# A change to a kernel

A Trainium2 kernel in Tile for eight cores. Each change is traced through the code before it is run; then its result is given, and at the end why.

## The inputs

From the reference program:

~~~python
kernel_name = 'mk_macaron_d1_jaxref_r8_ae60fc'
_drawn_inputs = setup_float32
def setup_float32(seed: int=0):
    np.random.seed(seed)
    _w = jnp.asarray
    def _L0_attn_setup():
        import jax, jax.numpy as jnp
        import numpy as np
        DIM = 128
        DIM_HEAD = 16
        HEADS = 8
        EPS = 1e-05
        def rms_norm(x, gamma):
            n = jnp.sqrt(jnp.sum(x * x, axis=-1, keepdims=True))
            return gamma * (x / jnp.maximum(n, 1e-12)) * x.shape[-1] ** 0.5
        def second_taylor_expansion(x):
            d = x.shape[-1]
            x0 = jnp.ones(x.shape[:-1] + (1,), dtype=x.dtype)
            x2 = jnp.einsum('...i,...j->...ij', x, x) * 0.5 ** 0.5
            x2 = x2.reshape(x.shape[:-1] + (d * d,))
            return jnp.concatenate([x0, x, x2], axis=-1)
        key = jax.random.key(0)
        ks = jax.random.split(key, 4)
        b, n = (4, 1024)
        dim_inner = DIM_HEAD * HEADS
        x = jax.random.normal(ks[0], (b, n, DIM), dtype=jnp.float32)
        gamma = jnp.ones((DIM,), dtype=jnp.float32)
        w_q = jax.random.normal(ks[1], (DIM, dim_inner), dtype=jnp.float32) * DIM ** (-0.5)
        w_kv = jax.random.normal(ks[2], (DIM, dim_inner * 2), dtype=jnp.float32) * DIM ** (-0.5)
        w_out = jax.random.normal(ks[3], (dim_inner, DIM), dtype=jnp.float32) * dim_inner ** (-0.5)
        return {'x': x, 'gamma': gamma, 'w_q': w_q, 'w_kv': w_kv, 'w_out': w_out}
    _L0_attn_in = _L0_attn_setup()
    def _L0_ffn_setup():
        import jax, jax.numpy as jnp
        import numpy as np
        D, H, O, E, TOPK = (128, 512, 128, 8, 2)
        B, L = (2, 256)
        ROUTE_SCALE = 1.0
        key = jax.random.key(0)
        ks = jax.random.split(key, 7)
        gb = float(np.sqrt(6.0 / (E + D)))
        return {'x': jax.random.normal(ks[0], (B, L, D), dtype=jnp.float32), 'gate_w': jax.random.uniform(ks[1], (E, D), jnp.float32, -gb, gb), 'gate_b': jnp.zeros((E,), jnp.float32), 'w1': jax.random.normal(ks[2], (E, D, H), jnp.float32) * 0.02, 'b1': jnp.zeros((E, H), jnp.float32), 'w2': jax.random.normal(ks[3], (E, H, O), jnp.float32) * 0.02, 'b2': jnp.zeros((E, O), jnp.float32)}
    _L0_ffn_in = _L0_ffn_setup()
    _d = {'L0_attn_x': _L0_attn_in['x'], 'L0_attn_gamma': _L0_attn_in['gamma'], 'L0_attn_w_q': _L0_attn_in['w_q'], 'L0_attn_w_kv': _L0_attn_in['w_kv'], 'L0_attn_w_out': _L0_attn_in['w_out'], 'L0_ffn_gate_w': _L0_ffn_in['gate_w'], 'L0_ffn_gate_b': _L0_ffn_in['gate_b'], 'L0_ffn_w1': _L0_ffn_in['w1'], 'L0_ffn_b1': _L0_ffn_in['b1'], 'L0_ffn_w2': _L0_ffn_in['w2'], 'L0_ffn_b2': _L0_ffn_in['b2']}
    _x0 = _d['L0_attn_x']
    _d['L0_attn_x'] = jax.random.normal(jax.random.fold_in(jax.random.key(0), 1), (8, 512, 128), dtype=_x0.dtype)
    del _x0
    return _d
def setup_float32(seed=0):
    import zlib
    import numpy as np
    out = dict(_drawn_inputs(seed))
    spreads = {'L0_attn_gamma': (1.0, 0.2),
     'L0_ffn_gate_b': (0.0, 0.8),
     'L0_ffn_b1': (0.0, 0.49),
     'L0_ffn_b2': (0.0, 0.1)}
    factors = {}
    for name, (base, spread) in spreads.items():
        noise = np.random.default_rng([zlib.crc32(name.encode()), seed]).standard_normal(out[name].shape)
        drawn = base * np.exp(spread * noise) if base else spread * noise
        out[name] = jnp.asarray(drawn.astype(out[name].dtype))
    for name, factor in factors.items():
        out[name] = (out[name] * factor).astype(out[name].dtype)
    return out
def setup_inputs():
    return {k: jnp.asarray(v).astype(jnp.bfloat16) for k, v in setup_float32(0).items()}
~~~

## The kernel

This version passes the check below. Parts that the changes do not touch are left out, as marked.

~~~python
import ml_dtypes
import numpy as np
import concourse.bass as bass
import concourse.tile as tile
from concourse import mybir
from concourse.ap import AP
BF = mybir.dt.bfloat16
F32 = mybir.dt.float32
ALU = mybir.AluOpType
ACTF = mybir.ActivationFunctionType
AX = mybir.AxisListType
ET = mybir.EngineType
E, D, H, O = 8, 128, 512, 128
NH, DH, NR = 8, 16, 9
C = 4
VW = DH + 1
NT, TR = 2, 64
TH = NH // NT
SW = TH * VW
NF = NR + 2
FOLD = (3, 4, 6, 7)
PARTS = ((6, 7, 8, NR, NR + 1), (0, 1, 2, 3, 4, 5))
def input_shard_spec():
    return {"L0_attn_x": (("core_a", "core_b", "hbm"), None, None)}
def _consts():
    ident = np.eye(128, dtype=np.float32)
# ... lines 27 to 31 left out
        mask[h * DH:(h + 1) * DH, :, h % TH, :] = 1.0 / 32.0
    mask[:, NR - 1] *= 0.5
    mask[:, NR] *= 8.0
    mask[:, NR + 1] = 1.0 / TR
    a = np.concatenate([ident, drop, mask.reshape(128, -1)], axis=1)
    return a.astype(ml_dtypes.bfloat16)
class Bank:
    def __init__(self, cls):
        self.cls, self.left, self.bank, self.writers, self.placed = cls, 0, None, [], None
        self.end = 0
        self.width = NT if cls == "o" else 1
    def f32(self, lo, hi, parts=128):
        return self.bank[0:parts, lo:hi]
    def bf(self, lo, hi, parts=128):
        return self.bank[0:parts, lo // 2:(hi + 1) // 2].bitcast(BF)
class Op:
    __slots__ = ("alts", "fn", "preds", "succs", "prio", "banks", "npred", "ends", "seq")
class Plan:
    CAPS = {"h": 4, "y": 3, "m": 3, "s": 2, "o": 2}
    def __init__(self):
        self.ops, self.writers = [], {}
        self.seq = 0
    def op(self, alts, fn, r=(), w=(), pw=(), pr=(), prio=None, bump=0):
        o = Op()
        o.alts, o.fn, o.succs = alts, fn, []
        o.banks = list(dict.fromkeys([*pw, *pr]))
        preds = []
        for k in r:
            preds += self.writers.get(k, [])
        for b in pr:
            preds += b.writers
        o.preds = list(dict.fromkeys(preds))
        for k in w:
            self.writers.setdefault(k, []).append(o)
        for b in pw:
            b.writers.append(o)
        for b in o.banks:
            b.left += 1
        self.seq += 1
        o.seq = self.seq
        o.prio = (self.seq if prio is None else prio) - bump
        o.npred = len(o.preds)
        for p in o.preds:
            p.succs.append(o)
        self.ops.append(o)
        return o
    @staticmethod
    def lat(a, b):
        if a == b:
            return {"PE": 0, "DVE": 125, "ACT": 140, "POOL": 105}.get(a, 60)
        if a == "DMA":
            return 0
        if a == "PE":
            return 205
        return 175 if b == "PE" else 145
    @staticmethod
    def rate(t):
        return 0.834 if t < 13650 else 0.4155 if t < 17070 else 0.5157
    def cost(self, eng, c, t):
        if eng != "PE":
            return c
        return c[1] * self.rate(t)
    @staticmethod
    def spots(bank_at, width):
        return [(max(bank_at[j] for j in range(i, i + width)), -i) for i in range(0, 8, width) if all(j in bank_at for j in range(i, i + width))]
    def run(self, t0, banks, psum):
        free = {"PE": t0, "DVE": t0, "ACT": t0, "POOL": 12500, "SP": t0}
        used = {k: 0 for k in self.CAPS}
        bank_at = {i: t0 for i in range(len(banks))}
        self.held = {i: [] for i in range(8)}
        ready, order = [], []
        for o in self.ops:
            if o.npred == 0:
                ready.append(o)
        while ready:
            cands = []
            for o in ready:
                new = [b for b in o.banks if b.bank is None]
                if new:
                    if used[new[0].cls] >= self.CAPS[new[0].cls]:
                        continue
                    spots = self.spots(bank_at, new[0].width)
                    if not spots:
                        continue
                    bt = min(spots)[0]
                for eng, (c, pen) in o.alts.items():
                    s = free.get(eng, t0)
                    for p in o.preds:
                        s = max(s, p.ends[1] + self.lat(p.ends[0], eng))
                    if new:
                        s = max(s, bt)
                    cands.append((s, pen, self.cost(eng, c, s), o, eng, c, new))
            best = None
            for s, pen, cc, o, eng, c, new in cands:
                k = s + pen
                for s2, pen2, _, o2, eng2, _, _ in cands:
                    if eng2 == eng and s < s2 + pen2 < s + 0.7 * cc and o2.prio < o.prio - 100 and len(o2.alts) == 1:
                        k = max(k, s2 + 1)
                if best is None or k < best[0][0] - 40 or (k <= best[0][0] + 40 and o.prio < best[0][1]):
                    best = ((k, o.prio), o, eng, c, s, new)
            if best is None:
                raise RuntimeError("plan deadlock")
            _, o, eng, c, s, new = best
            for b in new:
                _, i = min(self.spots(bank_at, b.width))
                i = -i
                for j in range(i, i + b.width):
                    del bank_at[j]
                b.since = s
                b.bank, b.placed = banks[i] if b.width == 1 else psum[:, i:i + b.width, :], i
                used[b.cls] += 1
            e = s + self.cost(eng, c, s)
            if eng != "DMA":
                free[eng] = e
            o.ends = (eng, e)
            order.append((s, len(order), o, eng))
            for b in o.banks:
                b.left -= 1
                b.end = max(b.end, e)
                if b.left == 0:
                    for j in range(b.placed, b.placed + b.width):
                        bank_at[j] = b.end + 190
                        self.held[j].append((b.since, b.end + 190))
                    used[b.cls] -= 1
            ready.remove(o)
            for q in o.succs:
                q.npred -= 1
                if q.npred == 0:
                    ready.append(q)
        order.sort(key=lambda v: (v[0], v[1]))
        return order
    def fillers(self, order, t0, until, make):
        pe = [(s, o.ends[1]) for s, _, o, eng in order if eng == "PE"]
        extra, t = [], t0
        for s, e in pe:
            if t >= until:
                break
            dur = 3 + 512 * self.rate(t)
            n = int((s - t - 60) / dur)
            if n > 0:
                idle = [i for i in range(8) if all(b <= t or a >= s for a, b in self.held[i])]
                if idle:
                    for j in range(n):
                        extra.append((t + j * dur, -1, make(idle[-1]), "PE"))
            t = max(t, e)
        return sorted(order + extra, key=lambda v: (v[0], v[1]))
def kernel(tc, ins, outs):
    nc = tc.nc
# ... lines 180 to 189 left out
    P = Plan()
    V = {"DVE": nc.vector, "POOL": nc.gpsimd, "ACT": nc.scalar}
    with tc.sbuf_pool(name="w", bufs=1) as wp, tc.psum_pool(name="ps", bufs=1) as pp:
        psum = pp.tile([128, 8, 512], F32, name="psum")
        banks = [psum[:, i, :] for i in range(8)]
        def sb(name, shape, dt=BF):
            return wp.tile(shape, dt, name=name)
# ... lines 197 to 220 left out
        vext = sb("vext", [128, C, NH, VW])
# ... lines 222 to 230 left out
        qT = sb("qT", [128, C, 128])
        kext = sb("kext", [128, C, NH, 2 * DH])
        klin = sb("klin", [128, C, NH, DH])
        phik = sb("phik", [128, C, NR, 128])
        phiq = sb("phiq", [128, C, NR, 128])
        sm_ = sb("smask", [128, NF, SW])
        s0 = sb("s0", [1, 1])
        on = sb("on", [128, C, NH, DH])
        oT = sb("oT", [128, C, 128])
        every = [sb("every01", [128, 8, 2, D])] + [sb(f"every{c}", [64, 8, 2 * D]) for c in (2, 3)]
        gbf = [sb(f"gbf{j}", [128, 2, 128]) for j in range(4)]
        nc.vector.memset(gw_sb[:], 0.0)
        nc.vector.memset(b2_sb[:], 0.0)
        for t in gbf:
            nc.gpsimd.memset(t[:], 0.0)
        nc.scalar.preload_act_table_set("natural_log_exp_and_others")
        w1v = w1[:, :, :].rearrange("e d h -> d e h")
        w2v = w2[:, :, :].rearrange("e (p k) o -> p e k o", k=4)
        def dma(q, dst, src, key, at):
            q.dma_start(out=dst, in_=src)
            P.op({"DMA": (0, 0)}, None, w=[key]).prio = at
            arrive[key] = at
        arrive = {}
        def loads(q, *items):
            for dst, src, key, at in items:
                dma(q, dst, src, key, at)
        parts = (slice(0, 1), slice(1, 3), slice(3, 5), slice(5, 8))
        w1l = [(w1r[:, sl, :], w1v[:, sl, :], f"w1r{i}", (12250, 13400, 15400, 18150)[i]) for i, sl in enumerate(parts)]
        w2l = [(w2_sb[:, sl], w2v[:, sl], f"w2{i}", (13800, 14600, 16950, 20050)[i]) for i, sl in enumerate(parts)]
        w1bl = {i: (w1b[0:127, 2 * i - 4:2 * i - 2, :], w1[e0:e0 + 2, D - 1, :].rearrange("(a e) h -> a e h", a=1).to_broadcast([127, 2, H]), f"w1b{i}", at) for i, e0, at in ((2, 3, 16150), (3, 6, 18900))}
        dma(nc.gpsimd, gw_sb[0:E, :], gw[:, :], "gw", 13400)
        loads(nc.sync, (x0[:, 0:2, :], x_in[:, 0:256, :].rearrange("b (p c) d -> p (b c) d", c=2), "x0a", 11020),
              (x0[:, 2:4, :], x_in[:, 256:512, :].rearrange("b (c p) d -> p (b c) d", c=2), "x0b", 11200),
              (w1_sb[127:128, :, :], b1[:, :].rearrange("(a e) h -> a e h", a=1), "b1", 11400), w2l[0], w1l[2], w1bl[2], w2l[2], w1l[3], w1bl[3], w2l[3])
        for c in range(C):
            P.writers[f"x0.{c}"] = P.writers["x0a" if c < 2 else "x0b"]
        dma(nc.gpsimd, gwT[127:128, 0, :], gb[:].rearrange("(a e) -> a e", a=1), "gb", 14300)
        loads(nc.scalar, (ca[:], ca_d[:, 0:256], "ca", 11350), w1l[0], w1l[1], w2l[1])
# ... lines 269 to 275 left out
        def grp_of(e):
            return 0 if e < 1 else 1 if e < 3 else 2 if e < 5 else 3
# ... lines 278 to 283 left out
        nc.gpsimd.memset(vext[:, :, :, DH:VW], 1.0)
        def pe(n, cols, fn, **k):
            P.op({"PE": ((n, cols), 0)}, lambda eng: fn(), **k)
        def dve(cost, fn, **k):
            P.op({"DVE": (cost, 0)}, lambda eng: fn(), **k)
        def act(cost, fn, **k):
            P.op({"ACT": (cost, 0)}, lambda eng: fn(), **k)
        def pool(cost, fn, **k):
            P.op({"POOL": (cost, 0)}, lambda eng: fn(), **k)
        def copy(eng, dst, src):
            if eng == "ACT":
                nc.scalar.copy(dst, src)
            else:
                V[eng].tensor_copy(dst, src)
        def stats(name, x, c):
            st, mv = sb(f"st{name}{c}", [128, 6], F32), sb(f"mv{name}{c}", [128, 2], F32)
            dve(202, lambda: nc.vector.bn_stats(st[:], x[:, c, :]), r=[f"{name}.{c}"], w=[f"st{name}{c}"])
            dve(75, lambda: nc.vector.bn_aggr(mv[:], st[:]), r=[f"st{name}{c}"], w=[f"mv{name}{c}"])
            return mv
        def transpose_to(src, srck, dst, dstk, c):
            b = Bank("m")
            pe(1, 128, lambda: nc.tensor.transpose(b.bf(0, 128), src, ident), r=[srck, "ca"], pw=[b])
            P.op({"DVE": (131, 0), "ACT": (158, 60)}, lambda eng: copy(eng, dst, b.bf(0, 128)), pr=[b], w=[dstk])
        def ln_ffn(i, xname, x, c):
            mv = stats(xname, x, c)
            rs = sb(f"rs{i}{c}", [128, 1], F32)
            act(188, lambda: nc.scalar.activation(rs[:], mv[:, 1:2], ACTF.Ln, bias=eps_t[:]), r=[f"mv{xname}{c}"], w=[f"rsl{i}{c}"])
            act(94, lambda: nc.scalar.activation(rs[:], rs[:], ACTF.Exp, scale=-0.5), r=[f"rsl{i}{c}"], w=[f"rs{i}{c}"])
            xn = xn_f[i]
            dve(256 if i else 223, lambda: nc.vector.tensor_scalar(xn[:, c, 0:D - 1], x[:, c, 0:D - 1], mv[:, 0:1], rs[:], ALU.subtract, ALU.mult), r=[f"rs{i}{c}", f"mv{xname}{c}"], w=[f"xn{i}{c}"])
            transpose_to(xn[:, c, :], f"xn{i}{c}", xT[i][:, c * 128:(c + 1) * 128], f"xT{i}{c}", c)
        def route(i, xname, x, cs):
            n, c0, c1 = len(cs), cs[0], cs[-1] + 1
            u = f"{i}{c0}"
            pl = Bank("m")
            def mm():
                for j, c in enumerate(cs):
                    o = pl.f32(j * E, (j + 1) * E)
                    xt = xT[i][:, c * 128:(c + 1) * 128]
                    nc.tensor.matmul(o, lhsT=xt, rhs=gwT[:, 0, :], start=True, stop=False)
                    nc.tensor.matmul(o, lhsT=xt, rhs=gwT[:, 1, :], start=False, stop=True)
            pe(2 * n, 60 * n, mm, r=[f"xT{i}{c}" for c in cs] + ["gwT", "gb"], pw=[pl])
            lg, t8, ex, em = (sb(f"{nm}{u}", [128, n, E], F32) for nm in ("lg", "t8", "ex", "em"))
            sm, gb_ = sb(f"sm{u}", [128, n, 1], F32), gbf[(c0 // 2 if i == 0 else c0)]
            dve(75, lambda: nc.vector.tensor_copy(lg[:], pl.f32(0, n * E).rearrange("p (n e) -> p n e", n=n)), pr=[pl], w=["lg" + u])
            def mx():
                for j in range(n):
                    nc.vector.max(t8[:, j, :], lg[:, j, :])
            dve(75 * n, mx, r=["lg" + u], w=["t8" + u])
            dve(75, lambda: nc.vector.tensor_tensor(ex[:], lg[:], t8[:, :, 0:1].to_broadcast([128, n, E]), ALU.subtract), r=["t8" + u], w=["exa" + u])
            act(105, lambda: nc.scalar.activation(ex[:], ex[:], ACTF.Exp), r=["exa" + u], w=["ex" + u])
            dve(75, lambda: nc.vector.tensor_tensor(em[:], lg[:], t8[:, :, 1:2].to_broadcast([128, n, E]), ALU.is_ge), r=["t8" + u], w=["ema" + u])
            dve(75, lambda: nc.vector.reduce_sum(sm[:, :, 0], ex[:], AX.X), r=["ex" + u], w=["sma" + u])
            dve(75, lambda: nc.vector.scalar_tensor_tensor(em[:], em[:], 0.5, ex[:], ALU.mult, ALU.mult), r=["ema" + u, "ex" + u], w=["em" + u])
            dve(75, lambda: nc.vector.reciprocal(sm[:], sm[:]), r=["sma" + u], w=["sm" + u])
            dve(75, lambda: nc.vector.tensor_tensor(gb_[:, 0:n, 0:E], em[:], sm[:].to_broadcast([128, n, E]), ALU.mult), r=["em" + u, "sm" + u], w=["gbf" + u])
            dve(75, lambda: nc.vector.tensor_tensor(g[i][:, c0:c1, :], em[:], sm[:].to_broadcast([128, n, E]), ALU.mult), r=["em" + u, "sm" + u], w=["g" + u])
            gT = sb(f"gT{u}", [128, n, 128])
            ptg, pb = Bank("m"), Bank("m")
            def tg():
                for j in range(n):
                    nc.tensor.transpose(ptg.bf(j * 128, (j + 1) * 128), gb_[:, j, :], ident)
            pe(n, 128 * n, tg, r=["gbf" + u, "ca"], pw=[ptg])
            dve(75 + 66 * n, lambda: nc.vector.tensor_copy(gT[:], ptg.bf(0, n * 128).rearrange("p (n t) -> p n t", n=n)), pr=[ptg], w=["gT" + u])
            def bb():
                for j in range(n):
                    nc.tensor.matmul(pb.f32(j * 128, (j + 1) * 128), lhsT=gT[:, j, :], rhs=b2_sb[:], start=True, stop=True)
            pe(n, 128 * n, bb, r=["gT" + u, "b2"], pw=[pb])
            dve(80 + 133 * n, lambda: nc.vector.tensor_tensor(acc[i][:, c0:c1, :], pb.f32(0, n * 128).rearrange("p (n o) -> p n o", n=n), x[:, c0:c1, :], ALU.add), pr=[pb], r=[f"{xname}.{c}" for c in cs], w=[f"acc{i}{c}" for c in cs])
            for c in cs:
                P.writers[f"g{i}{c}"] = P.writers["g" + u]
        def unit(i, c, e, ybank, j):
# ... lines 356 to 358 left out
            def l1():
                for k in range(4):
                    nc.tensor.matmul(hb.f32(k * 128, (k + 1) * 128), lhsT=w1e[:, k, :], rhs=xt, start=True, stop=True)
            pe(4, 512, l1, r=[f"xT{i}{c}", f"w1f{e}", "b1"], pw=[hb])
            h = hT[c][e]
            def relu(eng):
                src = hb.f32(0, 512).rearrange("p (k t) -> p k t", k=4)
                if eng == "ACT":
                    nc.scalar.activation(h[:], src, ACTF.Relu)
                else:
                    nc.vector.tensor_scalar(h[:], src, 0.0, None, ALU.max)
            P.op({"ACT": (478, 0), "DVE": (602, 150)}, relu, pr=[hb], w=[f"h{i}{c}{e}"])
            def l2():
                for k in range(4):
                    nc.tensor.matmul(ybank.f32(j * 128, (j + 1) * 128), lhsT=h[:, k, :], rhs=w2_sb[:, e, k, :], start=(k == 0), stop=(k == 3))
            pe(4, 512, l2, r=[f"h{i}{c}{e}", f"w2{grp_of(e)}"], pw=[ybank])
        def gate_pool(i, c, e0, yb, dst, dstk):
            t, a = yg[i][c][e0 // 4], acc[i]
            k = f"{i}{c}"
            u = f"{k}{e0}"
            gg = g[i][:, c, e0:e0 + 4].rearrange("p (e a) -> p e a", a=1).to_broadcast([128, 4, O])
            dve(602, lambda: nc.vector.tensor_tensor(t[:], yb.f32(0, 512).rearrange("p (e o) -> p e o", e=4), gg, ALU.mult), pr=[yb], r=["g" + k], w=["yga" + u])
            pool(623, lambda: nc.gpsimd.tensor_tensor(t[:, 0:2], t[:, 0:2], t[:, 2:4], ALU.add), r=["yga" + u], w=["ygb" + u])
            pool(383, lambda: nc.gpsimd.tensor_tensor(a[:, c, :], a[:, c, :], t[:, 0, :], ALU.add), r=["ygb" + u, "acc" + k], w=["acc" + k])
            pool(383, lambda: nc.gpsimd.tensor_tensor(dst, a[:, c, :], t[:, 1, :], ALU.add), r=["ygb" + u, "acc" + k], w=[dstk])
        def gate_chain(i, c, e, yb, j, dst, dstk):
            a = acc[i]
            k = f"{i}{c}"
            dve(263, lambda: nc.vector.scalar_tensor_tensor(dst, yb.f32(j * 128, (j + 1) * 128), g[i][:, c, e:e + 1], a[:, c, :], ALU.mult, ALU.add), pr=[yb], r=["g" + k, "acc" + k], w=[dstk])
        def ffn(i, cs, xout, name, split):
            e0 = 0
            for n in split:
                ys = {c: Bank("y") for c in cs}
                for j in range(n):
                    for c in cs:
                        unit(i, c, e0 + j, ys[c], j)
                for c in cs:
                    if n == 4 and c != C - 1:
                        fin_ = e0 == 4
                        gate_pool(i, c, e0, ys[c], xout[:, c, :] if fin_ else acc[i][:, c, :], f"{name}.{c}" if fin_ else f"acc{i}{c}")
                    else:
                        for j in range(n):
                            e = e0 + j
                            last = e == E - 1
                            gate_chain(i, c, e, ys[c], j, xout[:, c, :] if last else acc[i][:, c, :], f"{name}.{c}" if last else f"acc{i}{c}")
                e0 += n
        def attn_pre(c, seq_k, seq_q, last):
            P.seq = seq_k
            k = str(c)
            mv = stats("x1", x1, c)
            vv = sb(f"vv{c}", [128, 1], F32)
            xt = xTA[:, c * 128:(c + 1) * 128]
            if last:
                xc, xtc = sb("xc", [128, D]), sb("xtc", [128, 128])
                dve(196, lambda: nc.vector.tensor_scalar(xc[:], x1[:, c, :], mv[:, 0:1], None, ALU.subtract), r=["mvx1" + k], w=["xc" + k])
            dve(75, lambda: nc.vector.tensor_scalar(vv[:], mv[:, 1:2], 1e-29 / 128.0, None, ALU.max), r=["mvx1" + k], w=["vvb" + k])
            act(95, lambda: nc.scalar.activation(vv[:], vv[:], ACTF.Ln, scale=float(2.0 ** 50)), r=["vvb" + k], w=["vvc" + k])
            act(188, lambda: nc.scalar.activation(vv[:], vv[:], ACTF.Exp, scale=-0.5, bias=e50_t[:]), r=["vvc" + k], w=["vv" + k])
            if last:
                transpose_to(xc[:], "xc" + k, xtc[:], "xtc" + k, c)
            else:
                xtc = xTA[:, c * 128:(c + 1) * 128]
                dve(256, lambda: nc.vector.tensor_scalar(xnA[:, c, :], x1[:, c, :], mv[:, 0:1], vv[:], ALU.subtract, ALU.mult), r=["vv" + k], w=["xnA" + k])
                transpose_to(xnA[:, c, :], "xnA" + k, xt, "xTA" + k, c)
            b = Bank("m")
            def kv():
                nc.tensor.matmul(b.f32(0, 256), lhsT=xtc[:], rhs=wkv_g[:, 0:256], start=True, stop=True)
                nc.tensor.matmul(b.f32(384, 512), lhsT=xtc[:], rhs=wkv_g[:, 256:384], start=True, stop=True)
            pe(2, 384, kv, r=["xtc" + k if last else "xTA" + k, "wkv_g", "wkv_h"], pw=[b])
# ... lines 428 to 433 left out
            if last:
                act(357, lambda: nc.scalar.mul(kout, kin(), vv[:]), pr=[b], r=sc, w=["kext" + k])
                dve(202, lambda: nc.vector.tensor_scalar(vext[:, c, :, 0:DH], vin(), vv[:], None, ALU.mult), pr=[b], r=sc, w=["vext" + k])
            else:
                act(270, lambda: nc.scalar.copy(kout, kin()), pr=[b], w=["kext" + k])
                dve(202, lambda: nc.vector.tensor_copy(vext[:, c, :, 0:DH], vin()), pr=[b], w=["vext" + k])
            kc = kext[:, c]
            part = list(kc.ap[0])
            for name, r0, r1 in (("B", 6, NR), ("A", 1, 6)):
                n = r1 - r0
                in0 = AP(kc.tensor, kc.offset, [part, [0, n], [2 * DH, NH], [1, DH]])
                in1 = AP(kc.tensor, kc.offset + r0, [part, [1, n], [2 * DH, NH], [1, DH]])
                dst = phik[:, c, r0:r1].rearrange("p r (h i) -> p r h i", h=NH)
                cost = 70 + 66 * n
                P.op({"DVE": (cost, 0)} if c >= 2 else {"POOL": (90 + 250 * n, 0), "DVE": (cost, 700)}, lambda eng, dst=dst, in0=in0, in1=in1: V[eng].tensor_tensor(dst, in0, in1, ALU.mult), r=["kext" + k], w=[f"phik{name}{k}"])
            if last:
                dve(263, lambda: nc.vector.scalar_tensor_tensor(phk0, k2(), vv[:], kext[:, c, :, 0:DH], ALU.mult, ALU.mult), r=["kext" + k], pr=[b], w=["phikA" + k])
            else:
                dve(208, lambda: nc.vector.tensor_tensor(phk0, k2(), kext[:, c, :, 0:DH], ALU.mult), r=["kext" + k], pr=[b], w=["phikA" + k])
            pool(230, lambda: nc.gpsimd.tensor_copy(klin[:, c], kext[:, c, :, 0:DH]), r=["kext" + k], w=["klin" + k])
            P.seq = seq_q
            if last:
                dve(163, lambda: nc.vector.tensor_scalar(xnA[:, c, :], xc[:], vv[:], None, ALU.mult), r=["vv" + k, "xc" + k], w=["xnA" + k])
                transpose_to(xnA[:, c, :], "xnA" + k, xt, "xTA" + k, c)
            qb = Bank("m")
            pe(1, 128, lambda: nc.tensor.matmul(qb.f32(0, 128), lhsT=wqs[:, 0].rearrange("p h i -> p (h i)"), rhs=xt, start=True, stop=True), r=["xTA" + k, "wqs"], pw=[qb])
            act(158, lambda: nc.scalar.copy(qT[:, c, :], qb.f32(0, 128)), pr=[qb], w=["qT" + k])
            act(158, lambda: nc.scalar.activation(phiq[:, c, 0, :], qb.f32(0, 128), ACTF.Square), pr=[qb], w=["phiq" + k])
            for half in range(2):
                hb = Bank("m")
                def qs(half=half, hb=hb):
                    for r in range(4):
                        nc.tensor.matmul(hb.f32(r * 128, (r + 1) * 128), lhsT=wqs[:, 1 + half * 4 + r].rearrange("p h i -> p (h i)"), rhs=xt, start=True, stop=True)
                pe(4, 512, qs, r=["xTA" + k, "wqs"], pw=[hb])
                act(478, lambda half=half, hb=hb: nc.scalar.activation(phiq[:, c, 1 + half * 4:5 + half * 4, :], hb.f32(0, 512).rearrange("p (r t) -> p r t", r=4), ACTF.Square), pr=[hb], w=["phiq" + k])
        pgt, pg = Bank("m"), Bank("m")
        for c in (0, 1):
            ln_ffn(0, "x0", x0, c)
        pe(1, 128, lambda: nc.tensor.transpose(pgt.bf(0, 128), gw_sb[:], ident), r=["gw", "ca"], pw=[pgt])
        dve(70, lambda: nc.vector.tensor_copy(gw_t[:], pgt.bf(0, E)), pr=[pgt], w=["gw_t"])
        pe(1, 60, lambda: nc.tensor.matmul(pg.f32(0, E), lhsT=drop, rhs=gw_t[:], start=True, stop=True), r=["gw_t", "ca"], pw=[pg])
        dve(70, lambda: nc.vector.tensor_copy(gwT[0:127, 0, :], pg.f32(0, E, 127)), pr=[pg], w=["gwTa"])
        dve(70, lambda: nc.vector.tensor_tensor(gwT[0:127, 1, :], pg.f32(0, E, 127), gwT[0:127, 0, :], ALU.subtract), pr=[pg], r=["gwTa"], w=["gwT"])
        def fold(e):
            if e in FOLD:
                P.op({"DVE": (340, 0), "POOL": (1110, 0)}, lambda eng: V[eng].tensor_tensor(w1_sb[0:127, e, :], w1r[0:127, e, :], w1b[0:127, FOLD.index(e), :], ALU.subtract), r=[f"w1r{grp_of(e)}", f"w1b{grp_of(e)}"], w=[f"w1f{e}"])
                return
            b = Bank("h")
            pe(1, 512, lambda: nc.tensor.matmul(b.f32(0, 512), lhsT=drop, rhs=w1r[:, e, :], start=True, stop=True), r=[f"w1r{grp_of(e)}", "ca"], pw=[b])
            P.op({"ACT": (478, 0), "DVE": (602, 0)}, lambda eng: copy(eng, w1_sb[0:127, e, :], b.f32(0, 512, 127)), pr=[b], w=[f"w1f{e}"])
        fold(0)
        fold(1)
        P.seq += 100
        base = P.seq
        route(0, "x0", x0, (0, 1))
        for e in range(2, E):
            fold(e)
        P.seq = base - 90
        ffn(0, (0, 1), x1, "x1", (4, 4))
        P.seq = base + 300
        for c in (2, 3):
            ln_ffn(0, "x0", x0, c)
        route(0, "x0", x0, (2, 3))
        pool(894, lambda: nc.gpsimd.tensor_scalar(wkv_g[:, 0:256], wkvr[:], gam[:, 0:1], None, ALU.mult), r=["wkvr", "gam"], w=["wkv_g"])
        wk3 = wkv_g[:, 0:128].rearrange("p (h i) -> p h i", h=NH)
        dve(200, lambda: nc.vector.reduce_sum(ksum[:, :, 0], wk3, AX.X), r=["wkv_g"], w=["ksum"])
        dve(230, lambda: nc.vector.scalar_tensor_tensor(wkv_g[:, 256:384].rearrange("p (h i) -> p h i", h=NH), wk3, 2.0, ksum[:].to_broadcast([128, NH, DH]), ALU.mult, ALU.subtract), r=["ksum"], w=["wkv_h"])
        wqa = wqr[:, :, :]
        wpart = list(wqa.ap[0])
        win0 = AP(wqa.tensor, wqa.offset, [wpart, [0, NR - 1], [2 * DH, NH], [1, DH]])
        win1 = AP(wqa.tensor, wqa.offset + 1, [wpart, [1, NR - 1], [2 * DH, NH], [1, DH]])
        pool(500, lambda: nc.gpsimd.tensor_scalar(wqr[:, :, DH:2 * DH], wqr[:, :, 0:DH], gam[:, 0:1], None, ALU.mult), r=["wqr", "gam"], w=["wqg"])
        pool(500, lambda: nc.gpsimd.tensor_copy(wqr[:, :, 0:DH], wqr[:, :, DH:2 * DH]), r=["wqg"], w=["wqr2"])
        pool(300, lambda: nc.gpsimd.tensor_copy(wqs[:, 0], wqr[:, :, 0:DH]), r=["wqr2"], w=["wqs"])
        pool(2300, lambda: nc.gpsimd.tensor_tensor(wqs[:, 1:NR], win0, win1, ALU.add), r=["wqr2"], w=["wqs"])
        P.seq = base + 400
        ffn(0, (2,), x1, "x1", (4, 4))
        P.seq = base + 450
        ffn(0, (3,), x1, "x1", (2, 2, 2, 1, 1))
        attn_pre(0, base + 520, base + 900, False)
        attn_pre(1, base + 540, base + 920, False)
        attn_pre(2, base + 560, base + 940, False)
        attn_pre(3, base - 100, base + 700, True)
        P.seq = base + 800
        vx = [vext[:, c].rearrange("p h e -> p (h e)") for c in range(C)]
        sbk = [Bank("s"), Bank("s")]
        def state(c):
            def st(fs, bk):
                for j, r in enumerate(fs):
                    if r < NR:
                        lhs = phik[:, c, r, :]
                    elif r == NR:
                        lhs = klin[:, c].rearrange("p h i -> p (h i)")
                    else:
                        lhs = ones[:, 0:128]
                    for q in range(NT):
                        rows = slice(TR * q, TR * q + TR)
                        nc.tensor.matmul(bk.bank[rows, j * SW:(j + 1) * SW], lhsT=lhs[:, rows], rhs=vx[c][:, q * SW:(q + 1) * SW],
                                         start=(c == 0 and j == 0), stop=(c == C - 1), tile_position=(0, TR * q), skip_group_check=True)
            for i, (fs, bk) in enumerate(zip(PARTS, sbk)):
                need = [f"phikB{c}", f"klin{c}"] if i == 0 else [f"phikA{c}"]
                pe(len(fs), len(fs) * SW, lambda fs=fs, bk=bk: st(fs, bk), r=[*need, f"vext{c}", f"st{i}"], w=[f"st{i}"] if c == 0 else [], pw=[bk])
        for c in range(C):
            state(c)
        for i, (fs, bk) in enumerate(zip(PARTS, sbk)):
            n, f0 = len(fs), fs[0]
            dst = sm_[:, f0:f0 + n, :]
            dve(75 + 71 * n, lambda n=n, f0=f0, bk=bk, dst=dst: nc.vector.tensor_tensor(dst, bk.f32(0, n * SW).rearrange("p (r s) -> p r s", r=n), mask[:, f0:f0 + n, :], ALU.mult), pr=[bk], r=["mask"], w=[f"sm{i}"])
        def attn_out(cs):
            po = Bank("o")
            u = str(cs[0])
            for j, c in enumerate(cs):
                for i, fs in enumerate(PARTS):
                    def mm(j=j, c=c, i=i, fs=fs):
                        for r in fs:
                            lhs = phiq[:, c, r, :] if r < NR else qT[:, c, :] if r == NR else ones[:, 0:128]
                            for q in range(NT):
                                rows = slice(TR * q, TR * q + TR)
                                nc.tensor.matmul(po.bank[:, q, j * SW:(j + 1) * SW], lhsT=lhs[rows], rhs=sm_[rows, r, :],
                                                 start=(r == PARTS[0][0]), stop=(r == PARTS[1][-1]), tile_position=(TR * q, 0), skip_group_check=True)
                    pe(len(fs), len(fs) * SW, mm, r=[f"phiq{c}", f"qT{c}", f"sm{i}", "oc" + u], w=["oc" + u], pw=[po])
            n = len(cs)
            dn = sb(f"dn{u}", [128, NT, n, TH, 1], F32)
            pv = lambda: po.bank[:, :, 0:n * SW].rearrange("p q (h e) -> p q h e", e=VW)
            dv = dn[:].rearrange("p q c h a -> p q (c h) a")
            dve(90, lambda: nc.vector.tensor_scalar(dv, pv()[:, :, :, DH:VW], 1e-5, None, ALU.max), pr=[po], w=["dna" + u])
            dve(110, lambda: nc.vector.reciprocal(dn[:], dn[:]), r=["dna" + u], w=["dn" + u])
            for j, c in enumerate(cs):
                dve(200, lambda j=j, c=c: nc.vector.tensor_tensor(on[:, c].rearrange("p (q h) e -> p q h e", q=NT), pv()[:, :, TH * j:TH * (j + 1), 0:DH], dn[:, :, j].to_broadcast([128, NT, TH, DH]), ALU.mult), pr=[po], r=["dn" + u], w=[f"on{c}"])
            for c in cs:
                attn_proj(c)
        def attn_proj(c):
            k = str(c)
            transpose_to(on[:, c].rearrange("p h i -> p (h i)"), "on" + k, oT[:, c, :], "oT" + k, c)
            pf = Bank("m")
            pe(1, 128, lambda: nc.tensor.matmul(pf.f32(0, 128), lhsT=oT[:, c, :], rhs=wo_sb[:], start=True, stop=True), r=["oT" + k, "wo"], pw=[pf])
            dve(210, lambda: nc.vector.tensor_tensor(x2[:, c, :], pf.f32(0, 128), x1[:, c, :], ALU.add), pr=[pf], w=[f"x2.{c}"])
        hold = {}
        def send(c):
            k = f"fin.{c}"
            dst = every[0][:, :, c] if c < 2 else every[c - 1][:]
            how = "R p f -> S p R f" if c < 2 else "R (p a) f -> S p R (a f)"
            def go(eng):
                cc = hold["cc"]
                cc.remote_dma_broadcast_einops(dst, fin[:, c, :], remote_sem=cc.sems[c], repeat=how, sizes=None if c < 2 else {"a": 2})
            P.op({"POOL": (520, 0)}, go, r=[k], w=[f"sent{c}"])
            def store(eng):
                cc = hold["cc"]
                cc.wait_inc(cc.sems[c], 16, acquire=[dst])
                if c == 0:
                    return
                if c == 1:
                    nc.sync.dma_start(out=out[:, 0:256, :].rearrange("b (p c) d -> p b (c d)", c=2), in_=every[0][:].rearrange("p b c d -> p b (c d)"))
                else:
                    nc.sync.dma_start(out=out[:, c * 128:(c + 1) * 128, :].rearrange("b (p a) d -> p b (a d)", a=2), in_=dst)
            P.op({"SP": (2000, 0)}, store, r=[f"sent{c}"])
        for cs in ((0,), (1,), (2, 3)):
            P.seq = 2000 + 60 * cs[0]
            attn_out(cs)
            for c in cs:
                P.seq = 2020 + 60 * c
                ln_ffn(1, "x2", x2, c)
                route(1, "x2", x2, (c,))
        for c in range(C):
            P.seq = 2030 + 100 * c
            ffn(1, (c,), fin, "fin", ((4, 4), (4, 4), (2, 2, 2, 2), (2, 2, 1, 1, 1, 1))[c])
            send(c)
        for o in P.ops:
            if o.fn is None:
                o.ends = ("DMA", o.prio)
                for q in o.succs:
                    q.npred -= 1
        P.ops = [o for o in P.ops if o.fn is not None]
        order = P.run(9400, banks, psum)
        class Dummy:
            def __init__(self, i):
                self.fn = lambda eng: nc.tensor.matmul(banks[i], lhsT=ones[:, 0:128], rhs=ones[:], start=True, stop=True)
        order = P.fillers(order, 9400, 60000, Dummy)
        with tc.collective(replica_groups=[list(range(8))], shared_outs=[e[:] for e in every], sems=C) as cc:
            hold["cc"] = cc
            with tc.manual_schedule(engines={ET.PE, ET.Activation, ET.DVE, ET.Pool, ET.SP}):
                for _, _, o, eng in order:
                    o.fn(eng)
~~~

## The check

Each version is built for the chip and then run in the instruction-level simulator with its race detector on. The run must end, and the outputs must be finite and agree with the reference within bounds. A version can fail by a data race, a semaphore race, a deadlock, NaN or inf, wrong values, a read of memory that it has not written, or a refusal by the build. The simulator fills memory that was never written with NaN and refuses most reads of bytes that still belong to an earlier tile. Tile gives a tile its slot at its first write; tiles of one tag take their slots in the order in which the code first writes them, while other ready work may be reordered; a deadlock over slots is found when the kernel is built.

## Change 1, to the kernel above

~~~diff
--- before.py
+++ after.py
@@ -35,6 +35,23 @@
     mask[:, NR + 1] = 1.0 / TR
     a = np.concatenate([ident, drop, mask.reshape(128, -1)], axis=1)
     return a.astype(ml_dtypes.bfloat16)
+ORDER = """
+40' 7 8 9 0 110 111 10 1 2 3 112 113 117 118 119 120 41' 19 20 11 12 44' 142 4 5 13 6 14 15 121 21 22 114 139 16 17 18 38 39' 49 50 122 123 46 47 55
+23 24 25 26 28 115 52 58 186 187' 143 144 51 116' 149 150' 146 48 59 60 61 62' 124 125 126 129 127 56 57 53 54 27 30 29 31 32 147 178 179 64 65 152
+153' 42 43 81 82 78 79' 67 68 63 87 88' 128 131 34 35 194 195 84 85 155 156 69 90 91 66 80 93 94 45 99 96 97 33 74 75 70 71 130 132 133 36 37 76 72 77
+73 86 92 140 141 134 83 98 102 103 135 100 101 89 162 171 172 136 137 138 95 106 165 166' 196 154 181 182' 180 163 164 202 203 151 104 105 210 211 212
+213 214 167 197 189 190 107 108 109 232 233 234 235 236 183 184 185 204 145 157 168 148 158 191 159 160 161 188 192 193 173 169 170 174 175 176 177
+198 199 200 201 206 207 208 215 216 217' 218 228 219 224 229 222 221 225 227 230 205 237 238 209 276 277 278 279 254 239 282 283' 247 248 255 256 257
+220 223 240 242 241 246 245 243' 250 244 258 259 280 281 291 249 284 286 285 289 260 290 287 251 292 293' 252 253 294 296 295 261 262 274 264 263 265
+268 266 275 267 272 273 269 271 270 297 298 231 301 303 307 305 302 306 304 288 308 299 300 309 373 342 310 343 374 375 376 344 345 346 347 348' 349
+377 378 379 381 380 385 386' 387 350 351 352 353 382 383 388 411 354 355 356 357' 473 486 358 412 413 414 384 389 390 391 392 474 492 493 415 416 417'
+476 477 483 484 487' 488 393 394 359 360 361 363 395 470 471' 362 364 365 366 367 368 467 468 504 505 517 518 396 397 398 401 399 400 402 403 404 405
+406 494 489 490 472 512 513 478 369 370 501 502 469 418 419 420 423 421 485 407 408 491 495 496 509 510 475 479 480 506 409 410 371 372 481 482 497
+498 499 503 507 508 520 521 422 424 425 528 529 543 544 514 511 515 538 525 526 535 546 426 427 428 429 519 516 522 430 431 432 536 537 527 530 539
+540 547 548 551 552 563 564 555 556 545 559 560 523 524 553 531 532 557 533 541 542 549 550 561 554 558 562 565 566 567 226 311 312 313 314 315 316
+317' 318 319 320 321 322 323 324 325 326 436 439 327 433 437 442 443 458 444 440 459 441 328 329 332 330 331 455 460 333 335 452 453 454 334 336 338
+339 340 341 337 449 450 451 438 434 456' 457 461 462 435 445 446 447 448 463 464 465 466 500 534 568
+"""
 class Bank:
     def __init__(self, cls):
         self.cls, self.left, self.bank, self.writers, self.placed = cls, 0, None, [], None
@@ -45,15 +62,13 @@
     def bf(self, lo, hi, parts=128):
         return self.bank[0:parts, lo // 2:(hi + 1) // 2].bitcast(BF)
 class Op:
-    __slots__ = ("alts", "fn", "preds", "succs", "prio", "banks", "npred", "ends", "seq")
+    __slots__ = ("alts", "fn", "preds", "banks", "ends", "tiles")
 class Plan:
-    CAPS = {"h": 4, "y": 3, "m": 3, "s": 2, "o": 2}
     def __init__(self):
         self.ops, self.writers = [], {}
-        self.seq = 0
-    def op(self, alts, fn, r=(), w=(), pw=(), pr=(), prio=None, bump=0):
+    def op(self, alts, fn, r=(), w=(), pw=(), pr=(), tiles=False):
         o = Op()
-        o.alts, o.fn, o.succs = alts, fn, []
+        o.alts, o.fn, o.tiles = alts, fn, tiles
         o.banks = list(dict.fromkeys([*pw, *pr]))
         preds = []
         for k in r:
@@ -67,12 +82,6 @@
             b.writers.append(o)
         for b in o.banks:
             b.left += 1
-        self.seq += 1
-        o.seq = self.seq
-        o.prio = (self.seq if prio is None else prio) - bump
-        o.npred = len(o.preds)
-        for p in o.preds:
-            p.succs.append(o)
         self.ops.append(o)
         return o
     @staticmethod
@@ -87,62 +96,32 @@
     @staticmethod
     def rate(t):
         return 0.834 if t < 13650 else 0.4155 if t < 17070 else 0.5157
-    def cost(self, eng, c, t):
-        if eng != "PE":
-            return c
-        return c[1] * self.rate(t)
-    @staticmethod
-    def spots(bank_at, width):
-        return [(max(bank_at[j] for j in range(i, i + width)), -i) for i in range(0, 8, width) if all(j in bank_at for j in range(i, i + width))]
     def run(self, t0, banks, psum):
         free = {"PE": t0, "DVE": t0, "ACT": t0, "POOL": 12500, "SP": t0}
-        used = {k: 0 for k in self.CAPS}
         bank_at = {i: t0 for i in range(len(banks))}
         self.held = {i: [] for i in range(8)}
-        ready, order = [], []
-        for o in self.ops:
-            if o.npred == 0:
-                ready.append(o)
-        while ready:
-            cands = []
-            for o in ready:
-                new = [b for b in o.banks if b.bank is None]
-                if new:
-                    if used[new[0].cls] >= self.CAPS[new[0].cls]:
-                        continue
-                    spots = self.spots(bank_at, new[0].width)
-                    if not spots:
-                        continue
-                    bt = min(spots)[0]
-                for eng, (c, pen) in o.alts.items():
-                    s = free.get(eng, t0)
-                    for p in o.preds:
-                        s = max(s, p.ends[1] + self.lat(p.ends[0], eng))
-                    if new:
-                        s = max(s, bt)
-                    cands.append((s, pen, self.cost(eng, c, s), o, eng, c, new))
-            best = None
-            for s, pen, cc, o, eng, c, new in cands:
-                k = s + pen
-                for s2, pen2, _, o2, eng2, _, _ in cands:
-                    if eng2 == eng and s < s2 + pen2 < s + 0.7 * cc and o2.prio < o.prio - 100 and len(o2.alts) == 1:
-                        k = max(k, s2 + 1)
-                if best is None or k < best[0][0] - 40 or (k <= best[0][0] + 40 and o.prio < best[0][1]):
-                    best = ((k, o.prio), o, eng, c, s, new)
-            if best is None:
-                raise RuntimeError("plan deadlock")
-            _, o, eng, c, s, new = best
-            for b in new:
-                _, i = min(self.spots(bank_at, b.width))
-                i = -i
-                for j in range(i, i + b.width):
-                    del bank_at[j]
-                b.since = s
-                b.bank, b.placed = banks[i] if b.width == 1 else psum[:, i:i + b.width, :], i
-                used[b.cls] += 1
-            e = s + self.cost(eng, c, s)
-            if eng != "DMA":
-                free[eng] = e
+        order, small = [], False
+        for word in ORDER.split():
+            o = self.ops[int(word.strip("'"))]
+            eng = list(o.alts)[word.endswith("'")]
+            c = o.alts[eng][0]
+            s = free[eng]
+            for p in o.preds:
+                s = max(s, p.ends[1] + self.lat(p.ends[0], eng))
+            for b in o.banks:
+                if b.bank is None:
+                    w = b.width
+                    s0, i = min((max(bank_at[j] for j in range(i, i + w)), -i) for i in range(0, 8, w) if all(j in bank_at for j in range(i, i + w)))
+                    i, s = -i, max(s, s0)
+                    for j in range(i, i + w):
+                        del bank_at[j]
+                    b.bank, b.placed, b.since = banks[i] if w == 1 else psum[:, i:i + w, :], i, s
+            if eng == "PE":
+                e = s + c[1] * self.rate(s) + (110 if o.tiles != small else 0)
+                small = o.tiles
+            else:
+                e = s + c
+            free[eng] = e
             o.ends = (eng, e)
             order.append((s, len(order), o, eng))
             for b in o.banks:
@@ -152,14 +131,7 @@
                     for j in range(b.placed, b.placed + b.width):
                         bank_at[j] = b.end + 190
                         self.held[j].append((b.since, b.end + 190))
-                    used[b.cls] -= 1
-            ready.remove(o)
-            for q in o.succs:
-                q.npred -= 1
-                if q.npred == 0:
-                    ready.append(q)
-        order.sort(key=lambda v: (v[0], v[1]))
-        return order
+        return sorted(order, key=lambda v: (v[0], v[1]))
     def fillers(self, order, t0, until, make):
         pe = [(s, o.ends[1]) for s, _, o, eng in order if eng == "PE"]
         extra, t = [], t0
@@ -248,9 +220,7 @@
         w2v = w2[:, :, :].rearrange("e (p k) o -> p e k o", k=4)
         def dma(q, dst, src, key, at):
             q.dma_start(out=dst, in_=src)
-            P.op({"DMA": (0, 0)}, None, w=[key]).prio = at
-            arrive[key] = at
-        arrive = {}
+            P.op({"DMA": (0, 0)}, None, w=[key]).ends = ("DMA", at)
         def loads(q, *items):
             for dst, src, key, at in items:
                 dma(q, dst, src, key, at)
@@ -402,8 +372,7 @@
                             last = e == E - 1
                             gate_chain(i, c, e, ys[c], j, xout[:, c, :] if last else acc[i][:, c, :], f"{name}.{c}" if last else f"acc{i}{c}")
                 e0 += n
-        def attn_pre(c, seq_k, seq_q, last):
-            P.seq = seq_k
+        def attn_pre(c, last):
             k = str(c)
             mv = stats("x1", x1, c)
             vv = sb(f"vv{c}", [128, 1], F32)
@@ -451,7 +420,6 @@
             else:
                 dve(208, lambda: nc.vector.tensor_tensor(phk0, k2(), kext[:, c, :, 0:DH], ALU.mult), r=["kext" + k], pr=[b], w=["phikA" + k])
             pool(230, lambda: nc.gpsimd.tensor_copy(klin[:, c], kext[:, c, :, 0:DH]), r=["kext" + k], w=["klin" + k])
-            P.seq = seq_q
             if last:
                 dve(163, lambda: nc.vector.tensor_scalar(xnA[:, c, :], xc[:], vv[:], None, ALU.mult), r=["vv" + k, "xc" + k], w=["xnA" + k])
                 transpose_to(xnA[:, c, :], "xnA" + k, xt, "xTA" + k, c)
@@ -483,14 +451,10 @@
             P.op({"ACT": (478, 0), "DVE": (602, 0)}, lambda eng: copy(eng, w1_sb[0:127, e, :], b.f32(0, 512, 127)), pr=[b], w=[f"w1f{e}"])
         fold(0)
         fold(1)
-        P.seq += 100
-        base = P.seq
         route(0, "x0", x0, (0, 1))
         for e in range(2, E):
             fold(e)
-        P.seq = base - 90
         ffn(0, (0, 1), x1, "x1", (4, 4))
-        P.seq = base + 300
         for c in (2, 3):
             ln_ffn(0, "x0", x0, c)
         route(0, "x0", x0, (2, 3))
@@ -506,15 +470,12 @@
         pool(500, lambda: nc.gpsimd.tensor_copy(wqr[:, :, 0:DH], wqr[:, :, DH:2 * DH]), r=["wqg"], w=["wqr2"])
         pool(300, lambda: nc.gpsimd.tensor_copy(wqs[:, 0], wqr[:, :, 0:DH]), r=["wqr2"], w=["wqs"])
         pool(2300, lambda: nc.gpsimd.tensor_tensor(wqs[:, 1:NR], win0, win1, ALU.add), r=["wqr2"], w=["wqs"])
-        P.seq = base + 400
         ffn(0, (2,), x1, "x1", (4, 4))
-        P.seq = base + 450
         ffn(0, (3,), x1, "x1", (2, 2, 2, 1, 1))
-        attn_pre(0, base + 520, base + 900, False)
-        attn_pre(1, base + 540, base + 920, False)
-        attn_pre(2, base + 560, base + 940, False)
-        attn_pre(3, base - 100, base + 700, True)
-        P.seq = base + 800
+        attn_pre(0, False)
+        attn_pre(1, False)
+        attn_pre(2, False)
+        attn_pre(3, True)
         vx = [vext[:, c].rearrange("p h e -> p (h e)") for c in range(C)]
         sbk = [Bank("s"), Bank("s")]
         def state(c):
@@ -532,7 +493,7 @@
                                          start=(c == 0 and j == 0), stop=(c == C - 1), tile_position=(0, TR * q), skip_group_check=True)
             for i, (fs, bk) in enumerate(zip(PARTS, sbk)):
                 need = [f"phikB{c}", f"klin{c}"] if i == 0 else [f"phikA{c}"]
-                pe(len(fs), len(fs) * SW, lambda fs=fs, bk=bk: st(fs, bk), r=[*need, f"vext{c}", f"st{i}"], w=[f"st{i}"] if c == 0 else [], pw=[bk])
+                pe(len(fs), len(fs) * SW, lambda fs=fs, bk=bk: st(fs, bk), r=[*need, f"vext{c}", f"st{i}"], w=[f"st{i}"] if c == 0 else [], pw=[bk], tiles=True)
         for c in range(C):
             state(c)
         for i, (fs, bk) in enumerate(zip(PARTS, sbk)):
@@ -551,7 +512,7 @@
                                 rows = slice(TR * q, TR * q + TR)
                                 nc.tensor.matmul(po.bank[:, q, j * SW:(j + 1) * SW], lhsT=lhs[rows], rhs=sm_[rows, r, :],
                                                  start=(r == PARTS[0][0]), stop=(r == PARTS[1][-1]), tile_position=(TR * q, 0), skip_group_check=True)
-                    pe(len(fs), len(fs) * SW, mm, r=[f"phiq{c}", f"qT{c}", f"sm{i}", "oc" + u], w=["oc" + u], pw=[po])
+                    pe(len(fs), len(fs) * SW, mm, r=[f"phiq{c}", f"qT{c}", f"sm{i}", "oc" + u], w=["oc" + u], pw=[po], tiles=True)
             n = len(cs)
             dn = sb(f"dn{u}", [128, NT, n, TH, 1], F32)
             pv = lambda: po.bank[:, :, 0:n * SW].rearrange("p q (h e) -> p q h e", e=VW)
@@ -579,30 +540,24 @@
             P.op({"POOL": (520, 0)}, go, r=[k], w=[f"sent{c}"])
             def store(eng):
                 cc = hold["cc"]
-                cc.wait_inc(cc.sems[c], 16, acquire=[dst])
                 if c == 0:
                     return
+                if c == 1:
+                    cc.wait_inc(cc.sems[0], 16, acquire=[every[0][:, :, 0]])
+                cc.wait_inc(cc.sems[c], 16, acquire=[dst])
                 if c == 1:
                     nc.sync.dma_start(out=out[:, 0:256, :].rearrange("b (p c) d -> p b (c d)", c=2), in_=every[0][:].rearrange("p b c d -> p b (c d)"))
                 else:
                     nc.sync.dma_start(out=out[:, c * 128:(c + 1) * 128, :].rearrange("b (p a) d -> p b (a d)", a=2), in_=dst)
             P.op({"SP": (2000, 0)}, store, r=[f"sent{c}"])
         for cs in ((0,), (1,), (2, 3)):
-            P.seq = 2000 + 60 * cs[0]
             attn_out(cs)
             for c in cs:
-                P.seq = 2020 + 60 * c
                 ln_ffn(1, "x2", x2, c)
                 route(1, "x2", x2, (c,))
         for c in range(C):
-            P.seq = 2030 + 100 * c
             ffn(1, (c,), fin, "fin", ((4, 4), (4, 4), (2, 2, 2, 2), (2, 2, 1, 1, 1, 1))[c])
             send(c)
-        for o in P.ops:
-            if o.fn is None:
-                o.ends = ("DMA", o.prio)
-                for q in o.succs:
-                    q.npred -= 1
         P.ops = [o for o in P.ops if o.fn is not None]
         order = P.run(9400, banks, psum)
         class Dummy:
~~~

### Trace

**Step 1. Hunks.**
- `ORDER`: a fixed string of op numbers; a prime picks the second engine in `alts`.
- `Op`/`Plan.op`: `prio`, `succs`, `npred` and `CAPS` go; `tiles` is added.
- `run`: walks `ORDER`, places PSUM banks and adds 110 ns to PE time at a `tiles` switch.
- `dma`: sets `ends` at once; `arrive` goes.
- `attn_pre` loses its two seq arguments; all `P.seq` lines go.
- `state`, `attn_out`: pass `tiles=True`.
- `store`: the wait on `cc.sems[0]` moves from the c=0 store to the c=1 store.
- The loop that gave DMA ops their `ends` goes.

**Step 2. Do the numbers match the ops?** After filtering on `fn`, `ln_ffn` c=0 is 0-6 and c=1 is 7-13. The gate weights are 14-18, folds 0 and 1 are 19-22, and route is 23-37. Folds 2..7 are 38,39 / 40 / 41 / 42,43 / 44 / 45. `ffn(0,(0,1))` is 46-109, `ln_ffn` c=2,3 is 110-123, route 124-138, and the weight ops 139-145. `ffn` c=2 is 146-177 and c=3 is 178-209. The `attn_pre` calls start at 210, 232, 254 (22 ops each) and 276 (25 ops). States are 301-308 and masks 309, 310. `attn_out` with its ln and route starts at 311, 342 and 373, ending at 432. Final ffn blocks of 34 start at 433, 467, 501 and 535, ending at 568. `ORDER` tops out at 568, so the count fits with no op hidden in the omitted lines.

**Step 3. Does each prime fall on an op with two engines?** 40', 41', 44' are folds 3, 4, 6, giving POOL, and all are SBUF operands. 39' is the fold 2 copy, giving DVE. 62', 79', 88', 150', 153', 166', 182', 187', 456', 471', 487' are relus, giving DVE from PSUM. 116', 217', 283', 293', 317', 348', 357', 386', 417' are transpose copies, giving ACT. 243' is `phikB1`, whose `alts` are POOL then DVE, giving DVE. No index error, and no POOL op gains a PSUM operand.

**Step 4. Can an op come before a pred?** That would read an unset `p.ends`.
- First: `40'` needs only DMA keys, and `P.op(...).ends = ("DMA", at)` sets those. `7 8 9 ... 10`, then 11, 12, 13 keep chunk 1's chain. 49 needs 13 and 20, both earlier; 55 needs 22, earlier.
- Early ffn: 74 needs 51, 57, 63, 69 and `g` op 33; all precede. 76 needs `acc` op 37, just before. 99 (expert 7) follows 45. 106 needs 83, 89, 95, 101, present.
- Middle: 158 needs 148, 151, 154, 157, present. 209 needs 205, which precedes it. 210 follows 105, 232 follows 109, 254 follows 177, 276 follows 209.
- State: 301 comes before 303, 307, 305; 302 before 306, 304, 308. 288, the last `phikA3` writer, comes before 308.
- Last: 311 needs 226, 227, 229, 231; 226 stands directly before it. 461 needs 451, 454, 457, 460; 463 needs 447, 448; all precede.

No inversion turns up.

**Step 5. Does chunk 3 before chunk 2 in the state bank break accumulation?** 307 carries `stop=(c == C - 1)` and 305 adds afterwards. The Trainium skill's PSUM page says `last_mm` behaves as flag 0 on the chip, and these matmuls pass `skip_group_check=True`, so nothing closes. `start=(c == 0 and j == 0)` is only in 301 and 302, first in their banks through the `st{i}` key; 301's later j columns find cleared bits and overwrite. Masks 309 and 310 depend on every writer through `pr=[bk]`. The sums are whole.

**Step 6. Can banks run out or overlap without `CAPS`?** A bank is deleted from `bank_at` when first used and returns at `b.left == 0` with `b.end + 190`. A new holder takes `max(s, s0)`, so sorting cannot put it ahead of the old reader. Chunk 0's `qb` is the odd one: 225 fills it, 227 reads it, and 226, which reads it too, stands in `ORDER` only after 567. It stays out of `bank_at` all that time, so no later op overwrites it.

Is a pair left for `Bank("o")`? At 373, with 342 next in `ORDER`, the open banks are `qb` and the second state bank (310 pending); the others have closed. Two singles can spoil at most two of four pairs, so two pairs remain for the two requests. Around 189, the open ones are y banks of 196, 154, 180, 164 and hidden banks of 197, 189: six. Around 519, they are `qb`, two y banks, 538, 535, 546 and 429: seven. 516 then frees one. The dense stretches fit eight.

**Step 7. Can a filler hit the long-held bank?** `idle` demands every interval in `self.held[i]` lie outside the gap. `b.since` is the placed start, and the interval closes at 226's end plus 190, so `qb` is excluded. The dummy operands, `ones`, are initialised in lines left out and used the same way by state.

**Step 8. Are buffers shared by both ffn passes reused too early?** `hT[c][e]` is rewritten by pass 1. That relu needs `x2.c`, hence 309 and 310, hence all four chunks' `x1`, hence every pass 0 `l2`. `gbf[0]` and `gbf[1]` follow the same chain. Emission is sorted by `s`, each start being at or after its preds' ends, and Tile adds the cross-engine waits.

**Step 9. Stores.** Sends are 465, 499, 533, 567 and stores 466, 500, 534, 568. `ORDER` sends c=1, 2, 3 and then c=0, ending `465 466 500 534 568`. Could store 1 wait on `sems[0]` ahead of the local send 0? Store 0 is planned after 465 and occupies SP for 2000, so 500 starts after it and is emitted after 465. SP then runs: wait `sems[0]` 16 acquiring `every[0][:, :, 0]`, wait `sems[1]` 16 acquiring `every[0][:, :, 1]`, and then the DMA that reads both halves. Each semaphore has one broadcast per core and one wait. Pool sends do not wait on SP, so no cycle forms between cores. `sems[2]` and `sems[3]` follow, each before its own DMA.

**Step 10. Removed names.** No printed line still uses `arrive`, `P.seq`, `prio` or `base`; `attn_pre` calls match `(c, last)`. The omitted lines of `attn_pre` and `unit` cannot be checked for them. The op count in step 2 shows they create no ops.

**Step 11. Forecast.** No fault was found. The riskiest new access is 226 reading `qb` long after 225; the `b.left == 0` release and the `held` test protect it. Next is the moved `sems[0]` wait, which stands before the only DMA that needs it. Residual risk is a miscounted token in `ORDER` or a builder rule on wait order. The version is expected to pass.

Verdict before the run: it passes the check (chance of passing: 88 in 100).

### Result

The version passed the check.

## Why change 1 passed

A near version read memory that it had not written, or went out of bounds:

~~~text
concourse.bass_interp.WorkerFailure: Worker process crashed during simulation: 1 (exit code 1), 2 (exit code 1), 3 (exit code 1), 4 (exit code 1), 5 (exit code 1), 6 (exit code 1), 7 (exit code 1), 8 (exit code 1)
Worker 1 raised RuntimeError: Attempt to read data for sbuf tensor every01_193 (id: 91) accessed memory that's partially uninitialized
(The other workers' errors are in this exception's `raised`, and on stderr.)
~~~

From that version to this one:

~~~diff
--- before.py
+++ after.py
@@ -48,8 +48,8 @@
 476 477 483 484 487' 488 393 394 359 360 361 363 395 470 471' 362 364 365 366 367 368 467 468 504 505 517 518 396 397 398 401 399 400 402 403 404 405
 406 494 489 490 472 512 513 478 369 370 501 502 469 418 419 420 423 421 485 407 408 491 495 496 509 510 475 479 480 506 409 410 371 372 481 482 497
-498 499 500 503 507 508 520 521 422 424 425 528 529 543 544 514 511 515 538 525 526 535 546 426 427 428 429 519 516 522 430 431 432 536 537 527 530
-539 540 547 548 551 552 563 564 555 556 545 559 560 523 524 553 531 532 557 533 534 541 542 549 550 561 554 558 562 565 566 567 568 226 311 312 313
-314 315 316 317' 318 319 320 321 322 323 324 325 326 436 439 327 433 437 442 443 458 444 440 459 441 328 329 332 330 331 455 460 333 335 452 453 454
-334 336 338 339 340 341 337 449 450 451 438 434 456' 457 461 462 435 445 446 447 448 463 464 465 466
+498 499 503 507 508 520 521 422 424 425 528 529 543 544 514 511 515 538 525 526 535 546 426 427 428 429 519 516 522 430 431 432 536 537 527 530 539
+540 547 548 551 552 563 564 555 556 545 559 560 523 524 553 531 532 557 533 541 542 549 550 561 554 558 562 565 566 567 226 311 312 313 314 315 316
+317' 318 319 320 321 322 323 324 325 326 436 439 327 433 437 442 443 458 444 440 459 441 328 329 332 330 331 455 460 333 335 452 453 454 334 336 338
+339 340 341 337 449 450 451 438 434 456' 457 461 462 435 445 446 447 448 463 464 465 466 500 534 568
 """
 class Bank:
@@ -63,5 +63,5 @@
         return self.bank[0:parts, lo // 2:(hi + 1) // 2].bitcast(BF)
 class Op:
-    __slots__ = ("alts", "fn", "preds", "succs", "prio", "banks", "ends", "tiles")
+    __slots__ = ("alts", "fn", "preds", "banks", "ends", "tiles")
 class Plan:
     def __init__(self):
@@ -541,7 +541,9 @@
             def store(eng):
                 cc = hold["cc"]
-                cc.wait_inc(cc.sems[c], 16, acquire=[dst])
                 if c == 0:
                     return
+                if c == 1:
+                    cc.wait_inc(cc.sems[0], 16, acquire=[every[0][:, :, 0]])
+                cc.wait_inc(cc.sems[c], 16, acquire=[dst])
                 if c == 1:
                     nc.sync.dma_start(out=out[:, 0:256, :].rearrange("b (p c) d -> p b (c d)", c=2), in_=every[0][:].rearrange("p b c d -> p b (c d)"))
~~~

The place most likely to break was the single output DMA for chunks 0 and 1. It reads all of `every[0]`, and `ORDER` now finishes chunk 0 last: send 465 stands behind sends 499, 533 and 567. What keeps it right is `cc.wait_inc(cc.sems[0], 16, acquire=[every[0][:, :, 0]])`, inside `if c == 1:` ahead of that DMA.

The deciding rule is that a `wait_inc` as called here only declares a count, and that of this core's reads and writes of the acquired buffer only the later ones wait for it.

The near version declared `cc.sems[0]` in store 466, last in `ORDER`, and ran store 500 right after 499. Its DMA then had the wait for `sems[1]` only and read the chunk 0 half before the broadcasts landed. The message's "every01_193 ... partially uninitialized" names that buffer, and in the printed code only store 500's DMA reads it.

The passing version also moves 500, 534 and 568 behind 466, so planned SP time puts store 1 after send 0. With that order the old placement of the wait would also have come before the DMA; either edit alone was not run. In the kernel before the change, the planner likely emitted store 0, with its wait, before store 1.

On a chip. No chip run of this version is shown, and a pass in the simulator leaves that open.

The trace in hindsight. The forecast was right. Step 9 decided it: it placed the `sems[0]` declaration before the DMA that reads both halves.

Step 9's "SP then runs: wait `sems[0]` 16" is false: `wait_inc` executes nothing there, and it is the DMA reading `every[0]` that waits for both counts. The conclusion stands.

Step 11 ranks 226 as "the riskiest new access"; the near run shows the `every[0]` read was the one that broke.

The recounts in steps 2 to 6 hold: 569 ops, 465 and 466 for chunk 0, six banks near 189, seven near 519. The pass settles the doubt about a miscounted token and about wait order for this build. Step 7 (`ones`) and step 10 rested partly on left-out lines.

To carry over. When a new order finishes one part of a shared receive buffer last, check that the `wait_inc` for every part is emitted before the one DMA that reads them all; a declaration emitted after that read does not protect it.
